# A change to a kernel

A Trainium2 kernel in Tile. Each change is traced through the code before it is run; then its result is given, and at the end why.

## The inputs

The reference program's inputs, by name, type and shape:

~~~text
L0_attn_x: float32 [2, 1024, 256]
L0_attn_Wq: float32 [256, 256]
L0_attn_bq: float32 [256]
L0_attn_Wk: float32 [256, 64]
L0_attn_bk: float32 [64]
L0_attn_Wv: float32 [256, 64]
L0_attn_bv: float32 [64]
L0_attn_Wo: float32 [256, 256]
L0_attn_bo: float32 [256]
L0_ffn_w_gate: int8 [256, 1024]
L0_ffn_w_up: int8 [256, 1024]
L0_ffn_w_down: int8 [1024, 256]
L0_ffn_s_gate: float32 [1024]
L0_ffn_s_up: float32 [1024]
L0_ffn_s_down: float32 [256]
L1_attn_Wq: float32 [256, 2048]
L1_attn_Wk: float32 [256, 2048]
L1_attn_Wv: float32 [256, 2048]
L1_attn_Wa: float32 [256, 16]
L1_attn_ba: float32 [16]
L1_attn_Wb: float32 [256, 16]
L1_attn_bb: float32 [16]
L1_attn_Wg: float32 [256, 2048]
L1_attn_Wo: float32 [2048, 256]
L1_attn_conv_q_w: float32 [2048, 1, 4]
L1_attn_conv_q_b: float32 [2048]
L1_attn_conv_k_w: float32 [2048, 1, 4]
L1_attn_conv_k_b: float32 [2048]
L1_attn_conv_v_w: float32 [2048, 1, 4]
L1_attn_conv_v_b: float32 [2048]
L1_attn_ln_w: float32 [128]
L1_attn_ln_b: float32 [128]
L1_ffn_up_weight: float32 [1024, 256]
L1_ffn_down_weight: float32 [256, 1024]
L1_ffn_up_scale: float32 [1024]
L1_ffn_down_scale: float32 [256]
L1_ffn_output_scale: float32 [1]
~~~

## The kernel

This version passes the check below. Parts that the changes do not touch are left out, as marked.

~~~python
from contextlib import ExitStack
from functools import partial
from itertools import chain
import numpy as np
import concourse.bass as bass
import concourse.tile as tile
from concourse import mybir
from concourse._compat import with_exitstack
F32 = mybir.dt.float32
F32R = mybir.dt.float32r
I8 = mybir.dt.int8
I32 = mybir.dt.int32
AF = mybir.ActivationFunctionType
ALU = mybir.AluOpType
AX = mybir.AxisListType
PSUM = bass.MemoryType.PSUM
P = 128
B, T, E = 2, 1024, 256
NT = B * T // P
TB = T // P
HQ, HKV, D = 32, 8, 8
G = HQ // HKV
ROW = 32
FF = 1024
NF = FF // P
H, DK, KS = 16, 128, 4
SCALE = DK ** -0.5
HP = 2
NS = H // HP
HT = 512
HC = HT // P
Q = 4
BL = P // Q
SB = BL // 2
U = HP * HC
EPS = 1e-5
NEG = -1e30
def constants():
# ... lines 39 to 43 left out
    cosT = np.tile(np.concatenate([cos, cos], 1).T, (P // D, 1))
    sinT = np.tile(np.concatenate([-sin, sin], 1).T, (P // D, 1))
    causal = np.where(j <= i, 0.0, NEG).astype(np.float32)
    idl = np.broadcast_to(np.eye(SB, dtype=np.float32), (P, SB, SB))
    ib = np.tile(np.eye(BL, dtype=np.float32), (Q, 1))
# ... lines 49 to 59 left out
LEAD, SETTLE = 1.7, 0.28
SPLIT = 0.75
NEXT = 3
DELAY = 7
FSTEP = 3
GBUFS = 3
AHEAD = 4
START = 29
RAW = 4
NORM, NORM_LAST = 'PDAPDAPD', 'DDADADAA'
UNIT, GAP = 120, 10
AT_ROWS, AT_QUERIES, AT_KC, AT_GATE, AT_SCORES = 1, 31, (42, 52), 61, (71, 81)
AT_KEYS, AT_DECAY, AT_TRIANGLE = 91, 113, (131, 141, 146)
AT_BLOCKS, BLOCK_STEP = (44, 52), 3.5
AT_LEVELS = 43, 53, 73, 83, 103, 113, 132, 142
AT_FFN = 24
AT_FINISH, AT_FINISH_LAST, AT_HALF = (41, 51, 101, 111), (31, 41, 71, 76), ((22, 30, 46), (12, 18, 36))
FFN0, FFN1, FFN1_LAST, FFN1_TAIL = 7.6, 22.0, 27.0, 40.0
class Places:
    def __init__(self, te):
        self.te, self.streams, self.count, self.held = te, [], 0, 0
    def add(self, gen, at, base=None, share=None, chain=False):
        self.count += 1
        self.streams.append([at, self.count, gen, at if base is None else base, share, chain])
    def run(self, end, idle=()):
        while True:
# ... lines 86 to 101 left out
class InLine:
    def __init__(self, tc):
        self.tc, self.strict, self.last, self.count = tc, False, None, 0
    def link(self, made):
        if self.strict and self.last is not None:
            self.tc.add_manual_dep(
                made.ins, self.last.ins.name,
                mybir.DependencyInfo(mybir.DependencyClass.NoSync, mybir.DependencyReason.DATA), reason="order",
            )
        self.last = made
        self.count += 1
        return made
def delta_rule(
    tc, a, w1d, xs, ident, load_tokens, store_tokens, mm3, sub_low, rsqrt, layernorm, open_pool, gx, gates, halves,
    before, out, up_scale, down_scale, te,
):
    nc = tc.nc
    left, cols, right, outer = ExitStack(), ExitStack(), ExitStack(), ExitStack()
# ... lines 120 to 124 left out
    dram = left.enter_context(tc.tile_pool(name="ddram", bufs=2, space=bass.MemoryType.DRAM))
    ps_p = open_pool(left, "ps_p", "left", 2, PSUM)
    ps_m = open_pool(left, "ps_m", "left", 2, PSUM)
    def open_late():
        pools["late"] = open_pool(right, "dlate", "right", 2)
        pools["w"] = open_pool(outer, "dw", "right")
        for name, bufs in (("c", 2), ("t", 1), ("l", 1)):
            pools[name] = open_pool(right, "ps_" + name, "right", bufs, PSUM)
    def load(src, shape, name, dtype=F32):
        t = cst.tile(shape, dtype, name=name, tag=name)
        nc.sync.dma_start(out=t, in_=src)
        return t
    def half_tile(pool, tag, bufs):
        return pool.tile([P, HT], F32, name=tag, tag=tag, bufs=bufs)
    def bank(pool, tag, name):
        return pool.tile([P, HT], F32, name=name, tag=tag)
    def q4(t):
        return t.rearrange("p (c t) -> p c t", t=P)
    cw = load(a["conv_w"], [P, 3, H, KS], "cw")
    cb = load(a["conv_b"], [P, 3, H], "cb")
    lnw = load(a["ln_w"], [P, 1], "lnw")
    lnb = load(a["ln_b"], [P, 1], "lnb")
    nc.vector.tensor_scalar(lnw, lnw, -0.5, None, ALU.mult)
    nc.vector.tensor_scalar(lnb, lnb, 0.5, None, ALU.mult)
    X = cst.tile([3 * BL, 2 * U, 2 * BL], F32, name="X", tag="X")
    nc.gpsimd.memset(X, 0.0)
    lo = cst.tile([P, 2 * U, BL], F32, name="lo", tag="lo")
    dt = cst.tile([P, 2 * U, BL], F32, name="dt", tag="dt")
# ... lines 153 to 155 left out
    halos = cst.tile([P, 3, H, KS - 1], F32, name="halos", tag="halos")
    ends = cst.tile([P, 3, H, KS - 1], F32, name="ends", tag="ends")
    def decay(hi, hd, which, tag):
        t = half_tile(early if tag == "da" else pools["w"], tag, 2)
        nc.sync.dma_start(out=t, in_=halves[hi]["dec"][which, hd].partition_broadcast(P))
        return t
    def weights(m, s):
        w = []
        for part in range(2):
            pool, name = pools["w"] if m == "g" else x2, f"w{m}{part}"
            t = pool.tile([P, 2, HP * P], F32R, name=name, tag=name, bufs=2 if m == "k" else 1)
            nc.sync.dma_start(
                out=t.bitcast(F32),
                in_=w1d[m, part][:, s * HP * P : (s + 1) * HP * P].rearrange("(k p) f -> p k f", p=P),
            )
            w.append(t)
        return w
    st = [dict() for _ in range(B * 2 * NS)]
    state, lines = [None] * NS, Places(te)
    last = B * 2 * NS - 1
    def place(i):
        return divmod(i, NS)
    def project(m, i, h):
        hi, s = place(i)
        if h == 0 and ("w" + m) not in st[i]:
            st[i]["w" + m] = weights(m, s)
        wh, wl = st[i]["w" + m]
        xh, xl = halves[hi]["xh"], halves[hi]["xl"]
        pp = bank(ps_p, "p", "pp")
        hs = slice(h * P, (h + 1) * P)
        for k in range(2):
            mm3(pp, wh[:, k, hs], wl[:, k, hs], xh[:, k, :], xl[:, k, :], k == 0, k == 1)
        return pp
    def carry(n):
        nc.gpsimd.memset(ends[:, n], 0.0)
        for d in range(1, KS):
            part = early.tile([P, H, KS - 1], F32, name="part", tag="tmp")
            w = cw[:, n, :, KS - 1 - d : KS - d].to_broadcast([P, H, d])
            nc.gpsimd.tensor_mul(part[:, :, 0:d], halos[:, n, :, KS - 1 - d :], w)
            nc.gpsimd.tensor_add(ends[:, n, :, 0:d], ends[:, n, :, 0:d], part[:, :, 0:d])
    def conv(m, i, h, bufs, pp):
        hi, s = place(i)
        n, hd = "qkv".index(m), s * HP + h
        acc = half_tile(early if m == "k" else conv_pool, m, bufs)
        with tc.high_priority():
            nc.scalar.activation(
                acc, pp, AF.Identity, bias=cb[:, n, hd : hd + 1], scale=cw[:, n, hd, KS - 1 : KS]
            )
            if hi % 2 == 0:
                nc.scalar.copy(halos[:, n, hd, :], pp[:, HT - KS + 1 :])
            for d in range(1, KS):
                nc.vector.scalar_tensor_tensor(
                    acc[:, d:], pp[:, 0 : HT - d], cw[:, n, hd, KS - 1 - d : KS - d], acc[:, d:], ALU.mult, ALU.add
                )
        if hi % 2:
            if s == 0 and h == 0:
                carry(n)
            nc.vector.tensor_add(acc[:, 0 : KS - 1], acc[:, 0 : KS - 1], ends[:, n, hd, :])
        nc.scalar.activation(acc, acc, AF.Silu)
        st[i][m, h] = acc
    def keys(i, t0):
        hi, s = place(i)
        col = halves[hi]["col"]
        pps = [project("k", i, h) for h in range(HP)]
        if i < last:
            st[i + 1]["wk"] = weights("k", place(i + 1)[1])
        for h in range(HP):
            conv("k", i, h, 10, pps[h])
        yield t0 + AT_DECAY - AT_KEYS
        lt = early.tile([P, U, P], F32, name="lt", tag="lt", bufs=5)
        st[i]["lt"] = lt
        nc.gpsimd.memset(lt[:, :, 0:1], 0.0)
        for h in range(HP):
            hd = s * HP + h
            dec = decay(hi, hd, 0, "da")
            d1 = early.tile([P, HC, P], F32, name="d1", tag="raw", bufs=RAW)
            nc.gpsimd.affine_select(
                d1, col[:, :, hd].unsqueeze(2).to_broadcast([P, HC, P]),
                pattern=[[0, HC], [1, P]], compare_op=ALU.is_equal, fill=0.0, base=0, channel_multiplier=-1,
            )
            e = half_tile(early, "at", 10)
            nc.vector.tensor_tensor_scan(e, dec, d1.rearrange("p c t -> p (c t)"), 0.0, ALU.mult, ALU.add)
            st[i]["at", h] = e
        for h in range(HP):
            yield t0 + AT_TRIANGLE[h] - AT_KEYS
            e, k = st[i]["at", h], st[i]["k", h]
            pkk = bank(ps_m, "m", "pkk")
            for c in range(HC):
                t = slice(c * P, (c + 1) * P)
                te.link(nc.tensor.matmul(pkk[:, t], lhsT=k[:, t], rhs=k[:, t], start=True, stop=True))
            nc.vector.scalar_tensor_tensor(
                lt[:, h * HC : (h + 1) * HC, 1:P], q4(pkk)[:, :, 1:P], SCALE, q4(e)[:, :, 0 : P - 1],
                ALU.mult, ALU.mult,
            )
        yield t0 + AT_TRIANGLE[2] - AT_KEYS
        n = i % 2
        if n == 0:
            st[i]["d1"] = dram.tile([Q, 2 * U, BL, BL], F32, name="d1_", tag="d1_")
        else:
            st[i]["d1"] = st[i - 1]["d1"]
        for q in range(Q):
            r = slice(q * BL, (q + 1) * BL)
            nc.sync.dma_start(
                out=st[i]["d1"][q, n * U : (n + 1) * U].rearrange("u j t -> j u t"), in_=lt[r, :, r]
            )
    def split_block(i):
        t = early.tile([P, 2 * SB * SB], F32, name="ll", tag="ll", bufs=1)
        b = lambda n: t[:, n * SB * SB : (n + 1) * SB * SB].rearrange("p (j t) -> p j t", t=SB)
        return b(0), b(1), t
    def blocks(i, psum):
        NB = Q * 2 * U
        ll, tt, dd = split_block(i)
        d1 = st[i]["d1"]
# ... lines 269 to 281 left out
        for j in range(SB - 1):
            n, m = j + 1, SB - 1 - j
            tmp = early.tile([P, 64], F32, name="tmp", tag="tmp")
# ... lines 285 to 291 left out
        d2_ = dram.tile([2, Q, 2 * U, SB, SB], F32, name="d2_", tag="d2_")
# ... lines 293 to 303 left out
    def levels(i, psum):
        dd = st[i]["dd"]
# ... lines 306 to 311 left out
        n0 = early.tile([P, 2 * U, BL], F32, name="n0", tag="tt", bufs=1)
        nc.vector.scalar_tensor_tensor(
            n0, p0, -1.0, ib.unsqueeze(1).to_broadcast([P, 2 * U, BL]), ALU.mult, ALU.add
        )
        yield AT_LEVELS[1]
        px = bank(*psum, "px").rearrange("p (u t) -> p u t", t=BL)
        with tc.high_priority():
            for v in range(2 * U):
                for r in quarter:
                    te.link(nc.tensor.matmul(px[r, v, :], lhsT=dt[r, v, :], rhs=n0[r, v, :], start=True, stop=True))
        nc.scalar.copy(X[0 : 3 * BL, :, 0:BL], px[0 : 3 * BL])
        nc.scalar.copy(X[quarter[1], :, BL : 2 * BL], px[quarter[1]])
        nc.vector.transpose(dd.rearrange("p u t -> p (u t)"), px.rearrange("p u t -> p (u t)"))
        for n in range(2):
            for r in quarter:
                nc.scalar.copy(st[i + n]["lt"][r, :, r], dd[r, n * U : (n + 1) * U])
        yield AT_LEVELS[2]
        b0, b1, b2, b3 = [slice(q * BL, (q + 1) * BL) for q in range(Q)]
        A, Z = slice(0, 64), slice(64, 128)
        us = [(n * U + u, st[i + n]["lt"], u) for n in range(2) for u in range(U)]
        p1 = bank(*psum, "p1").rearrange("p (u t) -> p u t", t=BL)
        with tc.high_priority():
            for v, lt, u in us:
                te.link(nc.tensor.matmul(p1[b1, v, :], lhsT=lt[b0, u, b1], rhs=X[b0, v, 0:BL], start=True, stop=True))
                te.link(nc.tensor.matmul(p1[b3, v, :], lhsT=lt[b2, u, b3], rhs=X[b2, v, 0:BL], start=True, stop=True))
        n1 = early.tile([P, 2 * U, BL], F32, name="n1", tag="tt", bufs=1)
        for r in (b1, b3):
            nc.scalar.activation(n1[r], p1[r], AF.Copy, scale=-1.0)
        yield AT_LEVELS[3]
        p2 = bank(*psum, "p2").rearrange("p (u t) -> p u t", t=BL)
# ... lines 342 to 351 left out
        for n in range(2):
# ... lines 353 to 357 left out
            n3 = early.tile([P, U, 64], F32, name="n3", tag="n3", bufs=1)
# ... lines 359 to 364 left out
            nc.scalar.copy(st[i + n]["lt"][A, :, Z], p4[A])
    def pair(m, i):
        pps = [project(m, i, h) for h in range(HP)]
        for h in range(HP):
            conv(m, i, h, 4, pps[h])
    def key_rows(i, h):
        k, e = st[i]["k", h], st[i]["at", h]
        pk = bank(ps_m, "m", "pk")
        for c in range(HC):
            t = slice(c * P, (c + 1) * P)
            te.link(nc.tensor.transpose(pk[:, t], k[:, t], ident))
        kc = conv_pool.tile([P, HC, P], F32, name="kc", tag="kc", bufs=4)
        nc.vector.scalar_tensor_tensor(
            kc, q4(pk), -SCALE, q4(e)[:, :, P - 1 : P].to_broadcast([P, HC, P]), ALU.mult, ALU.mult
        )
        st[i]["kc", h] = kc
    def scores(i, h):
        e, k, q = st[i]["at", h], st[i]["k", h], st[i]["q", h]
        pkq = bank(ps_m, "m", "pkq")
        for c in range(HC):
            t = slice(c * P, (c + 1) * P)
            te.link(nc.tensor.matmul(pkq[:, t], lhsT=k[:, t], rhs=q[:, t], start=True, stop=True))
        nc.vector.scalar_tensor_tensor(e, pkq, -SCALE, e, ALU.mult, ALU.mult)
    def decays(i):
        hi, s = place(i)
        st[i]["dg"] = [decay(hi, s * HP + h, 1, "dg") for h in range(HP)]
    def decayed(i, h):
        q, k, gs = st[i]["q", h], st[i]["k", h], st[i]["dg"][h]
        nc.gpsimd.tensor_mul(q4(k)[:, :, 1:P], q4(k)[:, :, 1:P], q4(gs)[:, :, 0 : P - 1])
        nc.gpsimd.tensor_mul(q, q, gs)
    def gate(i):
        pps = [project("g", i, h) for h in range(HP)]
        for h in range(HP):
            g = half_tile(pools["late"], "gt", 5)
            nc.scalar.activation(g, pps[h], AF.Tanh, scale=0.5)
            st[i]["gt", h] = g
    def others(i):
        pair("v", i)
        yield AT_QUERIES
        pair("q", i)
        for h in range(HP):
            yield AT_KC[h]
            key_rows(i, h)
        if i > 0:
            yield AT_GATE
            decays(i)
            gate(i)
        for h in range(HP):
            yield AT_SCORES[h]
            scores(i, h)
            if i > 0:
                decayed(i, h)
    def rest_of_first():
        decays(0)
        for h in range(HP):
            decayed(0, h)
        yield AT_GATE
        gate(0)
    def finish(i, o, m, chunks, places):
        hi, s = place(i)
        if s == 0:
            halves[hi]["x"] = load_tokens(pools["late"], hi * HC, HC)
        x = halves[hi]["x"]
        if chunks[0] == 0:
            st[i]["wo"] = []
            for part in range(2):
                t = pools["late"].tile([P, HP, E], F32R, name=f"wo{part}", tag=f"wo{part}", bufs=1)
                nc.sync.dma_start(
                    out=t.bitcast(F32),
                    in_=w1d["o", part][s * HP * P : (s + 1) * HP * P, :].rearrange("(h p) e -> p h e", p=P),
                )
                st[i]["wo"].append(t)
        wo = st[i]["wo"]
        c1, nc_ = chunks[0], len(chunks)
        t1 = slice(c1 * P, (c1 + nc_) * P)
        rs, nb = m[:, :, 2], m[:, :, 3]
        rsqrt(rs, m[:, :, 1], m[:, :, 4], m[:, :, 5], EPS * SCALE * SCALE, nc.gpsimd if i < last else None)
        nc.vector.scalar_tensor_tensor(nb, m[:, :, 0], -1.0, rs, ALU.mult, ALU.mult)
        for c in chunks:
            for h in range(HP):
                n = (c - c1) * HP + h
                oc, r1 = o[:, c, h, :], rs[:, n : n + 1]
                how = (NORM if i < last else NORM_LAST)[n]
                if how == "A":
                    nc.scalar.activation(oc, oc, AF.Identity, bias=nb[:, n : n + 1], scale=r1)
                else:
                    eng = nc.gpsimd if how == "P" else nc.vector
                    eng.tensor_scalar(oc, oc, m[:, n, 0:1], r1, ALU.subtract, ALU.mult)
        ys = []
        for h in range(HP):
            yield places[h]
            pt = bank(pools["t"], "t", "pt")[:, 0 : nc_ * P]
            for c in chunks:
                te.link(nc.tensor.transpose(pt[:, (c - c1) * P : (c - c1 + 1) * P], o[:, c, h, :], ident))
            y = half_tile(pools["late"], "y", 1)[:, 0 : nc_ * P]
            nc.scalar.activation(pt, pt, AF.Identity, bias=lnb, scale=lnw)
            nc.vector.scalar_tensor_tensor(y, st[i]["gt", h][:, t1], 1.0, pt, ALU.add, ALU.mult)
            yh = pools["late"].tile([P, HT], F32R, name="yh", tag="yh", bufs=2)[:, 0 : nc_ * P]
            yl = pools["late"].tile([P, HT], F32R, name="yl", tag="yl", bufs=2)[:, 0 : nc_ * P]
            (nc.gpsimd.tensor_copy if i < last else nc.scalar.copy)(yh, y)
            sub_low(nc.gpsimd if i < last else nc.vector, yl, y, yh)
            ys.append((yh, yl))
        for c0 in range(0, nc_, 2):
            yield places[2 + c0 // 2]
            pf = bank(pools["t"], "t", "pf").rearrange("p (c e) -> p c e", e=E)
            for c in range(2):
                for h in range(HP):
                    t = slice((c0 + c) * P, (c0 + c + 1) * P)
                    yh, yl = ys[h]
                    mm3(pf[:, c, :], yh[:, t], yl[:, t], wo[0][:, h, :], wo[1][:, h, :], h == 0, h == HP - 1)
            xc = x[:, c1 + c0 : c1 + c0 + 2, :]
            nc.vector.tensor_add(xc, pf, xc)
            if s == NS - 1:
                layernorm(gx, x, c1 + c0, 2)
                halves[hi]["done"] = c1 + c0 + 2
        if s == NS - 1 and hi < 2 * B - 1:
            store_tokens(xs, hi * HC, x)
    def recur(i):
        hi, s = place(i)
        ge = halves[hi]["ge"]
        M = state[s] if hi % 2 else None
        lt = st[i]["lt"]
        o = pools["late"].tile([P, HC, HP, P], F32, name="o", tag="o")
        m = pools["late"].tile([P, HC * HP, 6], F32, name="om", tag="om")
        def moments(c):
            for h in range(HP):
                st6 = pools["late"].tile([P, 6], F32, name="ost", tag="ost")
# ... lines 492 to 501 left out
        for c in range(HC):
# ... lines 503 to 511 left out
            prs = pools["late"].tile([P, HP * P], F32, name="prs", tag="prs")
            with tc.high_priority():
                nc.scalar.copy(prs, pr[:, 0 : HP * P])
            if c:
                yield 3 * GAP * c + 2
                moments(c - 1)
            yield 3 * GAP * c + GAP
            pw = bank(pools["c"], "c", "pw")
            for h in range(HP):
                r = slice(h * P, (h + 1) * P)
                te.link(nc.tensor.matmul(pw[:, r], lhsT=lt[:, h * HC + c, :], rhs=prs[:, r], start=True, stop=True))
            wc = pools["late"].tile([P, HP * P], F32, name="wc", tag="wc")
            with tc.high_priority():
                nc.scalar.copy(wc, pw[:, 0 : HP * P])
            yield 3 * GAP * c + 2 * GAP
            Mn = None
            if hi % 2 == 0 or c < HC - 1:
                pm = bank(pools["c"], "c", "pm")
                keep = dict(tag="S", bufs=NS) if c == HC - 1 else dict(tag="M")
                Mn = pools["late"].tile([P, HP * P], F32, name="M", **keep)
                for h in range(HP):
                    r = slice(h * P, (h + 1) * P)
                    te.link(nc.tensor.matmul(pm[:, r], lhsT=st[i]["kc", h][:, c, :], rhs=wc[:, r], start=True, stop=True))
                for h in range(HP):
                    r = slice(h * P, (h + 1) * P)
                    with tc.high_priority():
                        if M is None:
                            nc.vector.tensor_copy(Mn[:, r], pm[:, r])
# ... lines 540 to 552 left out
            M = Mn
            yield 3 * GAP * (c + 1) + (2 if c == HC - 1 else 0)
        state[s] = M
        moments(HC - 1)
    def raws(dtype=F32):
        return early.tile([P, KS - 1 + HT], dtype, name="raw", tag="raw", bufs=RAW)[:, 0:HT]
    def last_ffn():
        def ring(tag, shape, dtype=F32R, pool=early):
            bufs = {"k": 10, "at": 10, "lt": 5}.get(tag, 2)
            return pool.tile(shape, dtype, name="s" + tag, tag=tag, bufs=bufs)
# ... lines 563 to 576 left out
        parts.append([raws(F32R) for _ in range(2)])
# ... lines 578 to 581 left out
        ends = 2 * B - 1
        pieces = [(hi, 0, HC) for hi in range(ends)] + [(ends, c, HC // 2) for c in range(0, HC, HC // 2)]
        for j, (hi, c0, nc_) in enumerate(pieces):
# ... lines 585 to 598 left out
            for n in range(0, nc_, 2):
# ... lines 600 to 610 left out
                for k in range(2):
                    sub_low(nc.vector, xl[k][:, t], pt[:, k, :], xh[:, k, t])
                yield 0.5
            po = [bank(pools["l"], "l", "po")[:, w_], bank(ps_m, "m", "po")[:, w_]]
            for f in range(NF + 1):
                if f < NF:
                    ph = bank(ps_p, "p", "ph")[:, w_]
                    for k in range(2):
                        w = up[2 * k + f // 4][:, f % 4 * P : (f % 4 + 1) * P]
                        te.link(nc.tensor.matmul(ph, lhsT=w, rhs=xh[:, k, w_], start=(k == 0), stop=False))
                        te.link(nc.tensor.matmul(ph, lhsT=w, rhs=xl[k][:, w_], start=False, stop=(k == 1)))
                    h, (hh, hl) = hs[f % 2][:, w_], [parts[f % 3][i][:, w_] for i in range(2)]
                    nc.scalar.activation(h, ph, AF.Relu, scale=up_scale[:, f : f + 1])
                    nc.vector.tensor_copy(hh, h)
                    sub_low(nc.vector if f % 2 == 0 else nc.gpsimd, hl, h, hh)
                    yield 0.86 * nc_ / HC
                if f > 0:
                    g = f - 1
# ... lines 629 to 635 left out
            for d in range(2):
                nc.scalar.activation(ys[d][:, w_], po[d], AF.Copy, scale=down_scale[:, d : d + 1])
            for n in range(0, nc_, 2):
                pt = bank(ps_p, "p", "pt").rearrange("p (c e) -> p c e", e=E)
# ... lines 640 to 648 left out
    def drain(g):
        for _ in g:
            pass
    for i in range(-AHEAD, last + 1):
        te.strict = i >= 0
        t = i * UNIT
        if i == -2:
            drain(blocks(0, (ps_m, "m")))
            drain(before)
        if i == -1:
            drain(keys(3, 0))
            drain(levels(0, (ps_m, "m")))
            open_late()
        if i < -1:
            lines.add(keys(i + AHEAD, 0), t)
        elif i >= 0 and i + AHEAD <= last:
            lines.add(keys(i + AHEAD, AT_KEYS), t + AT_KEYS, t)
        if i == -2:
            lines.add(others(0), t)
        elif i == -1:
            lines.add(rest_of_first(), t)
        elif 0 <= i < last:
            lines.add(others(i + 1), t + AT_ROWS, t)
        if i >= 0:
            lines.add(recur(i), t, chain=True)
            if i % 2 == 0 and i + 2 <= last:
                lines.add(blocks(i + 2, (pools["l"], "l")), t + AT_BLOCKS[0], t)
            if i % 2 == 1 and i + 1 <= last:
                lines.add(levels(i + 1, (pools["l"], "l")), t + AT_LEVELS[0], t)
        hi, s = place(i + AHEAD + 1)
        if s == 0 and 0 < hi < 2 * B:
            lines.add(gates(hi, raws, (ps_m, "m")), t, share=3.1)
        if i == -AHEAD:
            lines.add(before, t, share=FFN0)
        if i == START:
            ffn1 = last_ffn()
# ... lines 685 to 698 left out
def tile_two_layers(ctx: ExitStack, tc: tile.TileContext, a, out):
    nc = tc.nc
    te = InLine(tc)
    const = ctx.enter_context(tc.tile_pool(name="const", bufs=1))
    drams = ctx.enter_context(tc.tile_pool(name="drams", bufs=1, space=bass.MemoryType.DRAM))
    xs = drams.tile([B * T, E], F32, name="xs", tag="xs")
    def load(pool, src, shape, dtype=F32, name=None, eng=None):
        t = pool.tile(shape, dtype, name=name, tag=name)
        (eng or nc.sync).dma_start(out=t, in_=src)
        return t
    def load_row(pool, src, n, name):
        t = pool.tile([P, n], F32, name=name, tag=name)
        nc.scalar.dma_start(out=t, in_=src.partition_broadcast(P))
        return t
    def sub_low(eng, lo, full, hi):
        eng.tensor_sub(lo, full, hi)
    ident = load(const, a["c_ident"], [P, P], name="ident")
    def load_tokens(pool, n, count, bufs=1, tag="xtok"):
        t = pool.tile([P, count, E], F32, name="xtok", tag=tag, bufs=bufs)
        nc.sync.dma_start(out=t, in_=xs[n * P : (n + count) * P, :].rearrange("(n p) e -> p n e", p=P))
        return t
    def store_tokens(dst, n, t):
        nc.sync.dma_start(out=dst[n * P : (n + t.shape[1]) * P, :].rearrange("(n p) e -> p n e", p=P), in_=t)
# ... lines 722 to 735 left out
    def layernorm(pool, x, t0, n, tag="ln"):
        m = pool.tile([P, n, 11], F32, name=tag, tag=tag)
        for i in range(n):
            nc.vector.bn_stats(m[:, i, 5:11], x[:, t0 + i, :])
            nc.vector.bn_aggr(m[:, i, 0:2], m[:, i, 5:11])
        rsqrt(m[:, :, 2], m[:, :, 1], m[:, :, 3], m[:, :, 4])
        for i in range(n):
            nc.vector.tensor_scalar(
                x[:, t0 + i, :], x[:, t0 + i, :], m[:, i, 0:1], m[:, i, 2:3], ALU.subtract, ALU.mult
            )
    def transpose_split(psum, tag, x, hi, lo, n, col):
        pt = psum.tile([P, 2, 2 * P], F32, name="pt", tag=tag)
        for k in range(2):
            for i in range(2):
                te.link(nc.tensor.transpose(pt[:, k, i * P : (i + 1) * P], x[:, n + i, k * P : (k + 1) * P], ident))
        nc.scalar.copy(hi[:, :, col : col + 2 * P], pt)
        sub_low(nc.vector, lo[:, :, col : col + 2 * P], pt, hi[:, :, col : col + 2 * P])
    def mm3(out, lhi, llo, rhi, rlo, k0=True, k1=True):
        te.link(nc.tensor.matmul(out, lhsT=lhi, rhs=rhi, start=k0, stop=False))
        te.link(nc.tensor.matmul(out, lhsT=lhi, rhs=rlo, start=False, stop=False))
        te.link(nc.tensor.matmul(out, lhsT=llo, rhs=rhi, start=False, stop=k1))
    def after(later, earlier):
        tc.add_manual_dep(
            later.ins, earlier.ins.name,
            mybir.DependencyInfo(mybir.DependencyClass.NoSync, mybir.DependencyReason.DATA), reason="order",
        )
    anchor = {}
    w1d = {}
    def split_weights(pool):
        for m in "kqvgo":
            for part in range(2):
                shape = [H * P, E] if m == "o" else [E, H * P]
                w1d[m, part] = drams.tile(shape, F32, name=f"w1{m}{part}", tag=f"w1{m}{part}")
        pieces = [(m, c, k) for c in range(0, H * P, 256) for m in "kqvgo" for k in range(2)]
        loaded = []
        def view(t, m, c, k):
            return t[c + k * P : c + (k + 1) * P, :] if m == "o" else t[k * P : (k + 1) * P, c : c + 256]
        split = []
        for n in range(len(pieces) + 2):
            if n < len(pieces):
                f = pool.tile([P, 256], F32, name="wf", tag="wf", bufs=2)
                after(nc.sync.dma_start(out=f, in_=view(a["w1" + pieces[n][0]], *pieces[n])), anchor["mm"])
                loaded.append(f)
            if 0 < n <= len(pieces):
                f = loaded[n - 1]
                hi = pool.tile([P, 256], F32R, name="wfh", tag="wfh", bufs=2)
                lo = pool.tile([P, 256], F32R, name="wfl", tag="wfl", bufs=2)
# ... lines 783 to 791 left out
    def open_pool(group, name, side, bufs=1, space=bass.MemoryType.SB):
        return group.enter_context(tc.tile_pool(name=name, bufs=bufs, side=side, space=space))
    halves = [dict() for _ in range(2 * B)]
    def gates(hi, raw, psum):
        hv = halves[hi]
        xh = hv["xh"] = gx.tile([P, 2, HT], F32R, name="x2h", tag="x2h")
        xl = hv["xl"] = gx.tile([P, 2, HT], F32R, name="x2l", tag="x2l")
        col = hv["col"] = gx.tile([P, HC, H], F32, name="col", tag="col")
        ge = hv["ge"] = gx.tile([P, H, HC], F32, name="ge", tag="ge")
        dec = hv["dec"] = drams.tile([2, H, HT], F32, name=f"dec{hi}", tag=f"dec{hi}")
        bank = lambda name: psum[0].tile([P, HT], F32, name=name, tag=psum[1])
# ... lines 803 to 817 left out
        nc.scalar.activation(ab, pab, AF.Sigmoid, bias=bab)
# ... lines 819 to 838 left out
        te.link(nc.tensor.matmul(pe, lhsT=ones, rhs=dg.rearrange("h g c -> h (g c)"), start=True, stop=True))
# ... lines 840 to 842 left out
    gx = open_pool(ctx, "gx", "right", 2)
    small = gx.tile([P, 2 * NF], F32, name="small", tag="small", bufs=1)
    bab, zero, down_scale, up_scale = small[0 : 2 * H, 0:1], small[:, 1:2], small[:, 2:4], small[:, NF:]
# ... lines 846 to 851 left out
    ones = gx.tile([H, P], F32, name="ones", tag="ones", bufs=1)
    nc.vector.memset(ones, 1.0)
    toks = open_pool(l0, "toks", "right")
    x = toks.tile([P, NT, E], F32, name="x", tag="x")
# ... lines 856 to 858 left out
    dram = keep.enter_context(tc.tile_pool(name="adram", bufs=1, space=bass.MemoryType.DRAM))
# ... lines 860 to 864 left out
    NW = 704
    wsrc = a["wqkv"].rearrange("(k p) f -> p k f", p=P)
    xsrc = a["xT"].rearrange("(k p) t -> p k t", p=P)
    def load_x(b, half):
        cols = slice(b * T + half * 512, b * T + half * 512 + 512)
        xf = work.tile([P, 2, 512], F32, name="xf", tag="xf", bufs=1)
        xh = gx.tile([P, 2, HT], F32R, name="x2h", tag="x2h")
        xl = gx.tile([P, 2, HT], F32R, name="x2l", tag="x2l")
# ... lines 873 to 880 left out
    whi = wat.tile([P, 2, NW], F32R, name="whi", tag="whi")
    wlo = wat.tile([P, 2, NW], F32R, name="wlo", tag="wlo")
    nc.gpsimd.dma_start(out=whi, in_=wsrc)
    for k in range(2):
        wf = work2.tile([P, NW], F32, name="wf", tag="es", bufs=4)
# ... lines 886 to 888 left out
    rope = wat.tile([P, 2, T], F32, name="rope", tag="rope")
# ... lines 890 to 894 left out
    masks = wat.tile([P, 2, P], F32R, name="masks", tag="masks")
    nc.gpsimd.dma_start(out=masks, in_=a["c_mask"])
    ident_4, mask_k = masks[:, 0, :].unsqueeze(1).to_broadcast([P, G, P]), masks[:, 1, :]
    NKT = 3
    kTs = [big.tile([P, G, T], F32R, name=f"kT{i}", tag=f"kT{i}") for i in range(NKT)]
    zo = wat.tile([P, P], F32, name="zo", tag="zo")
    nc.vector.memset(zo, 0.0)
    pat = load(wat, a["c_pat"], [P, G], name="pat", eng=nc.scalar)
    qds = [[dram.tile([4, G, ROW, T], F32, name=f"qd{b}{i}", tag=f"qd{b}{i}") for i in range(2)] for b in range(B)]
    ads = [[dram.tile([4, G, ROW, T], F32, name=f"ad{b}{i}", tag=f"ad{b}{i}") for i in range(2)] for b in range(B)]
    kds = [dram.tile([HKV, 3 * D, T], F32, name=f"kd{b}", tag=f"kd{b}") for b in range(B)]
    def clear_rows(b, m):
        nc.scalar.dma_start(
            out=qds[b][m][:, :, 3 * D :, :].rearrange("k g r (n t) -> (k g) r n t", t=P),
            in_=zo.unsqueeze(1).to_broadcast([P, TB, P]),
        )
    clear_rows(0, 0)
    def clear_keys(t, copy):
        for g in range(G):
            copy(t[:, g, :], pat[:, g : g + 1].to_broadcast([P, T]))
    clear_keys(kTs[0], nc.scalar.copy)
    vaugs = [big.tile([P, TB, HKV, ROW], F32, name=f"vaug{i}", tag=f"vaug{i}") for i in range(B)]
# ... lines 917 to 919 left out
    NMX = 3
    mxs = [wat.tile([P, TB, TB // 2, G], F32, name=f"mx{i}", tag=f"mx{i}") for i in range(NMX)]
    for t in mxs:
        nc.gpsimd.memset(t, -3e38)
    def project(b, m, half, xs):
        xh, xl = xs
        c0, nr = m * P, (P, P, 64)[m]
        c = slice(half * 512, half * 512 + 512)
        tt = []
        pp = ps_s.tile([P, 2, 512], F32, name="pp", tag="s")
        for r in range(2):
            w0 = c0 + r * 320
            for k in range(2):
                n = P if r else nr
                mm3(pp[0:n, r, :], whi[:, k, w0 : w0 + n], wlo[:, k, w0 : w0 + n],
                    xh[:, k, :], xl[:, k, :], k == 0, k == 1)
            t = work.tile([P, 512], F32, name="t", tag="t", bufs=4)
            nc.vector.scalar_tensor_tensor(
                t[0:nr], pp[0:nr, r, :], bqk[0:nr, 2 * m + r : 2 * m + r + 1], rope[0:nr, r, c], ALU.add, ALU.mult
            )
            tt.append(t)
        if m == 2:
            if half == 0:
                pool, tag, bufs = (work2, "es", 4) if b == 0 else (work, "xf", 1)
                vts[b] = pool.tile([P, 2, 512], F32, name="vt", tag=tag, bufs=bufs)
            nc.scalar.activation(vts[b][:, half, :], pp[:, 1, :], AF.Identity, bias=bqk[:, 5:6])
        t = tt[0]
        eng = nc.vector if b == 0 and m != 1 else nc.gpsimd
        eng.tensor_add(t[0:nr], t[0:nr], tt[1][0:nr])
        hi = work.tile([P, 512], F32R, name="hi", tag="hi")
        lo = work.tile([P, 512], F32R, name="lo", tag="lo")
        nc.scalar.copy(hi[0:nr], t[0:nr])
        sub_low(eng, lo[0:nr], t[0:nr], hi[0:nr])
        hf, lf = hi.bitcast(F32), lo.bitcast(F32)
        if m < 2:
            for s, src in enumerate((hf, hf, lf)):
                nc.sync.dma_start(
                    out=qds[b][m][:, :, s * D : s * D + D, c].rearrange("k g r t -> (k g) r t"), in_=src
                )
        else:
            for s, src in enumerate((hf, lf, hf)):
                nc.sync.dma_start(out=kds[b][:, s * D : s * D + D, c], in_=src[0:64, :])
    def values(b, half):
        pv = ps_e.tile([P, 4, P], F32, name="pv", tag="e")
        for i in range(4):
            te.link(nc.tensor.transpose(pv[:, i, :], vts[b][:, half, i * P : (i + 1) * P], ident))
        nc.vector.tensor_copy(
            vaugs[b][:, half * 4 : half * 4 + 4, :, 0:D], pv[:, :, 64:P].rearrange("p i (h d) -> p i h d", d=D)
        )
    def maxima(b, kv):
        kT = kTs[(b * HKV + kv) % NKT]
        qd = qds[b][kv // 4][kv % 4].rearrange("g r t -> (g r) t")
        qT = big.tile([P, T], F32R, name="qT", tag="qT", bufs=3)
# ... lines 973 to 981 left out
        for it in range(TB):
            q_ = qT[:, it * P : (it + 1) * P]
            for j0 in range(0, it + 1, 2):
                n = min(2, it + 1 - j0)
                ps = ps_s.tile([P, 2, 512], F32, name="ps", tag="s")
# ... lines 987 to 1001 left out
    def settle(b, kv):
        kT, qT, mx = settling.pop((b, kv))
        nm = work.tile([P, TB, G], F32, name="nm", tag="nm")
        nc.vector.tensor_reduce(nm, mx.rearrange("p t j g -> p t g j"), AX.X, ALU.max, negate=True)
        mp = work.tile([P, G, 2, TB], F32, name="mp", tag="mp")
# ... lines 1007 to 1009 left out
        pt = ps_e.tile([64, P], F32, name="pt", tag="e")
        te.link(nc.tensor.transpose(pt, mp.rearrange("p g s t -> p (g s t)"), ident))
        mr = work.tile([64, P], F32R, name="mr", tag="mr", bufs=1)
# ... lines 1013 to 1019 left out
    def attend(b, kv, done):
        qT, kT = ready.pop((b, kv))
        for ih in range(2):
            av = ps_av.tile([P, 512], F32, name="av", tag="av")
            njb = 4 * ih + 4
            for jb in range(njb):
                i0 = max(jb * P, ih * 512)
                w = (ih + 1) * 512 - i0
                es = work2.tile([P, G, 512], F32, name="es", tag="es", bufs=4)
                exps = []
                n = 512 // w
                for g0 in range(0, G, n):
                    ps = ps_e.tile([P, 512], F32, name="ps", tag="e")
# ... lines 1033 to 1051 left out
    def weigh(b, kv, ih, jb, av, es, i0, w, n, done, exps=None):
# ... lines 1053 to 1060 left out
        if jb == njb - 1:
            avs = work2.tile([P, 512], F32, name="avs", tag="avs", bufs=1)
# ... lines 1063 to 1067 left out
    def heads_out(b, m, ih, last):
        c = slice(ih * 512, (ih + 1) * 512)
        ad = ads[b][m][:, :, :, c]
        if ih == 0:
            yTs[b, m] = work2.tile([P, T], F32, name="yT", tag="yT")
        yT = yTs[b, m][:, c]
        rd = work2.tile([P, 512], F32, name="rd", tag="rd", bufs=1)
# ... lines 1075 to 1078 left out
        else:
            den = work2.tile([64, P], F32, name="den", tag="den", bufs=1)
# ... lines 1081 to 1085 left out
    def residual(b):
        if b == 0:
            wout["w"] = load(wout_pool, a["wo0"].rearrange("(k p) f -> p k f", p=P), [P, 2, E], name="wo0")
            wout["b"] = load_row(wout_pool, a["bo"], E, "bo")
        after(nc.sync.dma_start(
            out=x[:, b * TB : (b + 1) * TB, :],
            in_=a["x"][b * T : (b + 1) * T, :].rearrange("(n p) e -> p n e", p=P),
        ), anchor["mm"])
        for n in range(TB):
            nc.gpsimd.tensor_add(x[:, b * TB + n, :], x[:, b * TB + n, :], wout["b"])
    def layer_out(b, ih):
        for n in range(4 * ih, 4 * ih + 4):
            po = ps_e.tile([P, E], F32, name="po", tag="e")
            for k in range(2):
                te.link(nc.tensor.matmul(
                    po, lhsT=yTs[b, k][:, n * P : (n + 1) * P], rhs=wout["w"][:, k, :], start=(k == 0), stop=(k == 1)
                ))
            nc.vector.tensor_add(x[:, b * TB + n, :], po, x[:, b * TB + n, :])
        layernorm(gx, x, b * TB + 4 * ih, 4)
# ... lines 1105 to 1144 left out
                def done(ih, b=b, kv=kv):
                    if kv % 4 == 3:
                        heads_out(b, kv // 4, ih, b == B - 1 and kv == HKV - 1 and ih == 1)
                    if kv == HKV - 1:
                        late.append([DELAY, b, ih])
# ... lines 1150 to 1159 left out
    def open_ffn(group):
        wfp = open_pool(group, "wffn", "right")
        tiles = []
        for name, shape in (("w_gate", [P, 2, FF]), ("w_up", [P, 2, FF]), ("w_down", [P, NF, E])):
            t = wfp.tile(shape, F32R, name=name, tag=name)
# ... lines 1165 to 1168 left out
        half, both = [wfp.tile([P, NF], F32, name=name, tag=name) for name in ("half", "both")]
# ... lines 1170 to 1175 left out
        def new(tag, shape, bufs, dtype=F32):
            return pool.tile(shape, dtype, name=tag, tag=tag, bufs=bufs)
        def block(n):
# ... lines 1179 to 1183 left out
            po = [ps_o.tile([P, E], F32, name="po", tag="o") for _ in range(2)]
            for f in range(NF + 2):
                if f < NF:
                    ph = ps_h.tile([P, 2, 2 * P], F32, name="ph", tag="h")
# ... lines 1188 to 1227 left out
        def run(blocks):
            for n in blocks:
                yield from block(n)
        gpool = open_pool(gate_group, "graw", "right", GBUFS)
        def gate0():
            return gates(0, lambda t=F32: gpool.tile([P, HT], t, name="graw", tag="graw"), (ps_h, "h"))
# ... lines 1234 to 1270 left out
    keep.close()
    def rest():
        yield from ffn0(range(TB, NT, 2))
        ffn_group.close()
        l0.close()
    delta_rule(
        tc, a, w1d, xs, ident, load_tokens, store_tokens, mm3, sub_low, rsqrt, layernorm, open_pool, gx, gates, halves,
        rest(), out, up_scale, down_scale, te,
    )
def kernel(**inp):
    import concourse.bacc as bacc
    from concourse.bass_utils import run_bass_kernel_spmd
    def cols(v):
        return v.reshape(-1, P).T
    def words(v):
        return np.ascontiguousarray(v).view(np.int32)
    def turned(w):
        s = w.shape
        w = w.reshape(s[:-1] + (-1, 2, D // 2))
        return np.concatenate([w[..., 1:2, :], w[..., 0:1, :]], axis=-2).reshape(s)
    l0 = lambda n: np.asarray(inp["L0_" + n])
    l1 = lambda n: np.asarray(inp["L1_" + n])
    x = l0("attn_x").reshape(B * T, E)
    wq, wk = l0("attn_Wq"), l0("attn_Wk")
    bq, bk = l0("attn_bq"), l0("attn_bk")
    pad = lambda v: np.concatenate([v, v])
    arrays = {
        "x": x,
        "xT": x.T,
        "wqkv": np.concatenate([wq, wk, turned(wq), turned(wk), l0("attn_Wv")], axis=1),
        "bqk": np.stack([bq[:P], turned(bq)[:P], bq[P:], turned(bq)[P:], pad(bk), np.concatenate([turned(bk), l0("attn_bv")])], axis=1),
        "wo0": l0("attn_Wo"),
        "bo": l0("attn_bo"),
        "w_gate": words(l0("ffn_w_gate")),
        "w_up": words(l0("ffn_w_up")),
        "w_down": words(l0("ffn_w_down")),
        "s_gate": cols(l0("ffn_s_gate")),
        "s_up": cols(l0("ffn_s_up")),
        "s_down": l0("ffn_s_down"),
        "w1q": l1("attn_Wq"),
        "w1k": l1("attn_Wk"),
        "w1v": l1("attn_Wv"),
        "w1g": l1("attn_Wg"),
        "w1o": l1("attn_Wo"),
        "wab": np.concatenate([l1("attn_Wa"), l1("attn_Wb")], axis=1),
        "bab": np.concatenate([l1("attn_ba"), l1("attn_bb")]).reshape(2 * H, 1),
        "conv_w": np.stack([l1(f"attn_conv_{m}_w").reshape(H, P, KS) for m in "qkv"]).transpose(2, 0, 1, 3),
        "conv_b": np.stack([l1(f"attn_conv_{m}_b").reshape(H, P) for m in "qkv"]).transpose(2, 0, 1),
        "ln_w": l1("attn_ln_w").reshape(P, 1),
        "ln_b": l1("attn_ln_b").reshape(P, 1),
        "up": l1("ffn_up_weight").T,
        "dn": l1("ffn_down_weight").T,
        "up_s": cols(l1("ffn_up_scale")),
        "dn_s": cols(l1("ffn_down_scale")),
        "out_s": l1("ffn_output_scale"),
    }
    arrays.update(constants())
    nc = bacc.Bacc("TRN2", target_bir_lowering=False, num_devices=1)
    feed, aps = {}, {}
    for name, v in arrays.items():
        v = np.ascontiguousarray(v)
        feed["in_" + name] = v
        aps[name] = nc.dram_tensor("in_" + name, v.shape, mybir.dt.from_np(v.dtype), kind="ExternalInput").ap()
    out = nc.dram_tensor("out_0", (B * T, E), F32, kind="ExternalOutput").ap()
    with tile.TileContext(nc, schedule_with_timeline_sim=True) as tc:
        tile_two_layers(tc, aps, out)
    r = run_bass_kernel_spmd(nc, [feed], core_ids=[0])
    return r.results[0]["out_0"].reshape(B, T, E)
~~~

## The check

Each version is built for the chip and then run in the instruction-level simulator with its race detector on. The run must end, and the outputs must be finite and agree with the reference within bounds. A version can fail by a data race, a semaphore race, a deadlock, NaN or inf, wrong values, a read of memory that it has not written, or a refusal by the build. The simulator fills memory that was never written with NaN and refuses most reads of bytes that still belong to an earlier tile. Tile gives a tile its slot at its first write; tiles of one tag take their slots in the order in which the code first writes them, while other ready work may be reordered; a deadlock over slots is found when the kernel is built.

## Change 1, to the kernel above

~~~diff
--- before.py
+++ after.py
@@ -68,9 +68,9 @@
 RAW = 4
 NORM, NORM_LAST = 'PDAPDAPD', 'DDADADAA'
 UNIT, GAP = 120, 10
-AT_ROWS, AT_QUERIES, AT_KC, AT_GATE, AT_SCORES = 1, 31, (42, 52), 61, (71, 81)
+AT_ROWS, AT_QUERIES, AT_KC, AT_GATE, AT_GATE_ROWS, AT_SCORES = 1, 31, (42, 52), 61, 70.5, (71, 81)
 AT_KEYS, AT_DECAY, AT_TRIANGLE = 91, 113, (131, 141, 146)
-AT_BLOCKS, BLOCK_STEP = (44, 52), 3.5
+AT_BLOCKS, BLOCK_STEP = (44, 52), 2.2
 AT_LEVELS = 43, 53, 73, 83, 103, 113, 132, 142
 AT_FFN = 24
 AT_FINISH, AT_FINISH_LAST, AT_HALF = (41, 51, 101, 111), (31, 41, 71, 76), ((22, 30, 46), (12, 18, 36))
@@ -113,7 +113,7 @@
         return made
 def delta_rule(
     tc, a, w1d, xs, ident, load_tokens, store_tokens, mm3, sub_low, rsqrt, layernorm, open_pool, gx, gates, halves,
-    before, out, up_scale, down_scale, te,
+    before, out, up_scale, down_scale, te, after,
 ):
     nc = tc.nc
     left, cols, right, outer = ExitStack(), ExitStack(), ExitStack(), ExitStack()
@@ -171,7 +171,7 @@
             w.append(t)
         return w
     st = [dict() for _ in range(B * 2 * NS)]
-    state, lines = [None] * NS, Places(te)
+    state, lines, copied = [None] * NS, Places(te), []
     last = B * 2 * NS - 1
     def place(i):
         return divmod(i, NS)
@@ -204,7 +204,7 @@
             if hi % 2 == 0:
                 nc.scalar.copy(halos[:, n, hd, :], pp[:, HT - KS + 1 :])
             for d in range(1, KS):
-                nc.vector.scalar_tensor_tensor(
+                made = nc.vector.scalar_tensor_tensor(
                     acc[:, d:], pp[:, 0 : HT - d], cw[:, n, hd, KS - 1 - d : KS - d], acc[:, d:], ALU.mult, ALU.add
                 )
         if hi % 2:
@@ -213,6 +213,7 @@
             nc.vector.tensor_add(acc[:, 0 : KS - 1], acc[:, 0 : KS - 1], ends[:, n, hd, :])
         nc.scalar.activation(acc, acc, AF.Silu)
         st[i][m, h] = acc
+        return made
     def keys(i, t0):
         hi, s = place(i)
         col = halves[hi]["col"]
@@ -220,7 +221,7 @@
         if i < last:
             st[i + 1]["wk"] = weights("k", place(i + 1)[1])
         for h in range(HP):
-            conv("k", i, h, 10, pps[h])
+            taps = conv("k", i, h, 10, pps[h])
         yield t0 + AT_DECAY - AT_KEYS
         lt = early.tile([P, U, P], F32, name="lt", tag="lt", bufs=5)
         st[i]["lt"] = lt
@@ -234,7 +235,9 @@
                 pattern=[[0, HC], [1, P]], compare_op=ALU.is_equal, fill=0.0, base=0, channel_multiplier=-1,
             )
             e = half_tile(early, "at", 10)
-            nc.vector.tensor_tensor_scan(e, dec, d1.rearrange("p c t -> p (c t)"), 0.0, ALU.mult, ALU.add)
+            after(
+                nc.vector.tensor_tensor_scan(e, dec, d1.rearrange("p c t -> p (c t)"), 0.0, ALU.mult, ALU.add), taps
+            )
             st[i]["at", h] = e
         for h in range(HP):
             yield t0 + AT_TRIANGLE[h] - AT_KEYS
@@ -324,7 +327,9 @@
         nc.vector.transpose(dd.rearrange("p u t -> p (u t)"), px.rearrange("p u t -> p (u t)"))
         for n in range(2):
             for r in quarter:
-                nc.scalar.copy(st[i + n]["lt"][r, :, r], dd[r, n * U : (n + 1) * U])
+                (nc.gpsimd.tensor_copy if n else nc.scalar.copy)(
+                    st[i + n]["lt"][r, :, r], dd[r, n * U : (n + 1) * U]
+                )
         yield AT_LEVELS[2]
         b0, b1, b2, b3 = [slice(q * BL, (q + 1) * BL) for q in range(Q)]
         A, Z = slice(0, 64), slice(64, 128)
@@ -393,15 +398,19 @@
         nc.gpsimd.tensor_mul(q4(k)[:, :, 1:P], q4(k)[:, :, 1:P], q4(gs)[:, :, 0 : P - 1])
         nc.gpsimd.tensor_mul(q, q, gs)
     def gate(i):
-        pps = [project("g", i, h) for h in range(HP)]
+        st[i]["pg"] = [project("g", i, h) for h in range(HP)]
+    def gate_rows(i):
         for h in range(HP):
             g = half_tile(pools["late"], "gt", 5)
-            nc.scalar.activation(g, pps[h], AF.Tanh, scale=0.5)
+            made = nc.scalar.activation(g, st[i]["pg"][h], AF.Tanh, scale=0.5)
+            if copied:
+                after(made, copied[-1])
             st[i]["gt", h] = g
     def others(i):
-        pair("v", i)
-        yield AT_QUERIES
-        pair("q", i)
+        if i != 1:
+            pair("v", i)
+            yield AT_QUERIES
+            pair("q", i)
         for h in range(HP):
             yield AT_KC[h]
             key_rows(i, h)
@@ -409,6 +418,8 @@
             yield AT_GATE
             decays(i)
             gate(i)
+            yield AT_GATE_ROWS
+            gate_rows(i)
         for h in range(HP):
             yield AT_SCORES[h]
             scores(i, h)
@@ -418,8 +429,12 @@
         decays(0)
         for h in range(HP):
             decayed(0, h)
-        yield AT_GATE
+        for m in "vq":
+            pair(m, 1)
+    def gate_of_first():
         gate(0)
+        yield GAP
+        gate_rows(0)
     def finish(i, o, m, chunks, places):
         hi, s = place(i)
         if s == 0:
@@ -457,8 +472,9 @@
             for c in chunks:
                 te.link(nc.tensor.transpose(pt[:, (c - c1) * P : (c - c1 + 1) * P], o[:, c, h, :], ident))
             y = half_tile(pools["late"], "y", 1)[:, 0 : nc_ * P]
-            nc.scalar.activation(pt, pt, AF.Identity, bias=lnb, scale=lnw)
-            nc.vector.scalar_tensor_tensor(y, st[i]["gt", h][:, t1], 1.0, pt, ALU.add, ALU.mult)
+            with tc.high_priority():
+                nc.scalar.activation(pt, pt, AF.Identity, bias=lnb, scale=lnw)
+                nc.vector.scalar_tensor_tensor(y, st[i]["gt", h][:, t1], 1.0, pt, ALU.add, ALU.mult)
             yh = pools["late"].tile([P, HT], F32R, name="yh", tag="yh", bufs=2)[:, 0 : nc_ * P]
             yl = pools["late"].tile([P, HT], F32R, name="yl", tag="yl", bufs=2)[:, 0 : nc_ * P]
             (nc.gpsimd.tensor_copy if i < last else nc.scalar.copy)(yh, y)
@@ -522,7 +538,7 @@
                 te.link(nc.tensor.matmul(pw[:, r], lhsT=lt[:, h * HC + c, :], rhs=prs[:, r], start=True, stop=True))
             wc = pools["late"].tile([P, HP * P], F32, name="wc", tag="wc")
             with tc.high_priority():
-                nc.scalar.copy(wc, pw[:, 0 : HP * P])
+                copied.append(nc.scalar.copy(wc, pw[:, 0 : HP * P]))
             yield 3 * GAP * c + 2 * GAP
             Mn = None
             if hi % 2 == 0 or c < HC - 1:
@@ -622,7 +638,7 @@
                     h, (hh, hl) = hs[f % 2][:, w_], [parts[f % 3][i][:, w_] for i in range(2)]
                     nc.scalar.activation(h, ph, AF.Relu, scale=up_scale[:, f : f + 1])
                     nc.vector.tensor_copy(hh, h)
-                    sub_low(nc.vector if f % 2 == 0 else nc.gpsimd, hl, h, hh)
+                    sub_low(nc.vector if f % 2 == 0 or hi == ends else nc.gpsimd, hl, h, hh)
                     yield 0.86 * nc_ / HC
                 if f > 0:
                     g = f - 1
@@ -666,9 +682,11 @@
         if i == -2:
             lines.add(others(0), t)
         elif i == -1:
-            lines.add(rest_of_first(), t)
+            rest_of_first()
         elif 0 <= i < last:
             lines.add(others(i + 1), t + AT_ROWS, t)
+        if i == 0:
+            lines.add(gate_of_first(), t + AT_ROWS)
         if i >= 0:
             lines.add(recur(i), t, chain=True)
             if i % 2 == 0 and i + 2 <= last:
@@ -1275,7 +1293,7 @@
         l0.close()
     delta_rule(
         tc, a, w1d, xs, ident, load_tokens, store_tokens, mm3, sub_low, rsqrt, layernorm, open_pool, gx, gates, halves,
-        rest(), out, up_scale, down_scale, te,
+        rest(), out, up_scale, down_scale, te, after,
     )
 def kernel(**inp):
     import concourse.bacc as bacc
~~~

### Trace

1. Hunks in order.
- Constants: `AT_GATE_ROWS` = 70.5 is new; `BLOCK_STEP` goes from 3.5 to 2.2.
- `delta_rule` takes `after`; `copied` is a new list.
- `conv` returns its last vector tap; `keys` orders each scan after `taps`.
- `levels`: the diagonal copies of the second `lt` move to GpSimd.
- `gate` is split. `st[i]["pg"]` keeps two PSUM tiles of `ps_p` tag "p" across a yield, and `gate_rows` does the Tanh, ordered after `copied[-1]`.
- `others(1)` skips the v and q pairs; `rest_of_first` does them and is called directly; `gate_of_first` is new.
- `finish`: two operations become high priority.
- `recur`: the `wc` copy is recorded.
- `last_ffn`: `sub_low` is on VectorE when `hi == ends`.
- The call passes `after`.

2. Names. `after` is defined in `tile_two_layers` before the call and uses `.ins` of both arguments; engine calls return such objects, since `link` uses `made.ins`. In `conv`, `made` is set by `for d in range(1, KS)`, d = 1..3, so it always exists. `pair` ignores the return value. In `last_ffn`, `ends = 2 * B - 1` is an integer that hides the tile, so `hi == ends` compares integers. All names resolve.

3. Scan after taps. In `keys`, `taps` is the tap of h = 1, emitted before the yield to `AT_DECAY`; the scan comes later on the same VectorE. Does the tap need the scan? It needs `pp` and the Identity activation, both earlier. The edge points backwards in emission, so edges alone close no cycle.

4. GpSimd copies in `levels`. Operands are `lt[r, :, r]` and `dd[r, ...]`, both SBUF; `dd` is written by the vector transpose out of `px`. GpSimd never touches PSUM here. Later matmuls read `lt`, and Tile tracks that dependency between engines. Legal.

5. Direct `rest_of_first()` at i = -1. `decays(0)` needs `pools["w"]`, opened by `open_late()` in the same trip, before the call. `decayed(0, h)` needs q(0) and k(0) after `scores(0, h)`. `others(0)` was added at t = -240 and its last place is offset 81, that is -159, before -120. The body of `run` and its call are left out, but the earlier form also needed these by -120.

6. Pairs v and q of unit 1. `weights("v", 1)` uses `x2`; `halves[0]["xh"]` exists, since `keys(1)` used it. Tags v and q have 4 slots: units 0 and 1 take 2 + 2. v(2) comes at i = 1, after `recur(0)`. `key_rows(1)` at i = 0 needs k(1) and e(1), made at i = -3; `scores(1)` needs q(1), now made earlier. Nothing is unwritten.

7. `gate_of_first` at i = 0: `gate(0)` is at 1 and takes both "p" slots (`ps_p` has `bufs` 2); `gate_rows(0)` is at 11. `copied[-1]` is then the c = 0 copy, emitted at place 10. Does anything ask for a "p" slot in 1..11? `keys(4)` starts at 91, and `others(1)` no longer does its pairs. No printed stream does, so the Tanh frees the slots. Closed by `if i != 1`.

8. Middle trip, i = 10: `others(11)` does `pair("v")` at 1, `pair("q")` at 31, `gate(11)` at 61, rows at 70.5. `recur(10)` emits the pw matmul and `wc` copy for c at 30c + 10: 10, 40, 70, 100. So `copied[-1]` at 70.5 is the copy of c = 2. Both "p" banks are held from 61 until that Tanh. `keys(14)` asks for "p" at 91, later. `gates` uses `ps_m`; `blocks` and `levels` use `pools["l"]`; `finish` uses "t". Nothing in the window asks for "p".

9. Last trips, with the closing FFN. `last_ffn` contains `ph = bank(ps_p, "p", "ph")[:, w_]` and `pt = bank(ps_p, "p", "pt")`: the same pool, the same tag, two slots. It is created at `if i == START`, START = 29, while `last` = 31. Gates still run alongside: `others(30)` at i = 29 and `others(31)` at i = 30 (`0 <= i < last`).

10. In which trip does its main loop overlap? Its `po` holds `pools["l"]`, with one buffer, over many yields, and `levels(30)` uses that bank from 29·120 + 43 to 29·120 + 142, that is i = 30 place 22. With `AT_FFN = 24` the loop plausibly starts at i = 30 place 24. The add call (lines 685 to 698) is left out, so this start is inferred. It still covers `gate(31)` at place 61 of i = 30.

11. Rate: each yield of a full piece is 0.86, and most f have two. If `FFN1 = 22.0` is a share per UNIT of 120, a step is about 0.86 · 120 / 22 = 4.7 places, so about one `ph` tile falls between 61 and 70. `run` is left out, so the exact placing, and what its `idle` and `held` do, is not seen.

12. What happens to such a `ph`? Its first matmul needs a "p" slot, and both belong to `st[31]["pg"]`. They are released after `nc.scalar.activation(g, st[i]["pg"][h], AF.Tanh, scale=0.5)`. That is ordered by `after(made, copied[-1])` behind the c = 2 `wc` copy of `recur(30)`. That copy reads `pw`, whose matmuls are emitted at place 70, after `ph`. `te.strict` is true for i >= 0, so `link` puts every matmul behind `self.last`: pw stands behind ph.

13. The cycle: ph matmul → slot → Tanh → wc copy → pw matmul → ph matmul. Does priority help? No; each edge is a real condition for scheduling. In the earlier code the Tanh followed the projections in one segment without a yield, and needed no later matmul, so the slots came free. This closes as a deadlock over slots, provided that an FFN step is placed in the window.

14. Remaining places. In `finish`, high priority keeps dependencies: pt transposes, activation, then y. The activation's PSUM in-place write is fp32, and VectorE has one PSUM input there. `sub_low` on VectorE for the last piece has SBUF operands. `BLOCK_STEP` 2.2 shortens `blocks`: its printed start is 44 and its second part is at 52; its yields are left out. `gt` with 5 slots keeps its order: 0, 1, 2. `wg` with one buffer: `gate(1)` loads after the matmuls of `gate(0)`. No fault appears.

15. Weighing: no data hazard was found, since Tile orders the conflicting accesses that it sees. The one serious finding is the two `ps_p` banks held across places 61 to 70.5 while the last FFN takes the same tag, with a Tanh tied to a later matmul. It would be found when the kernel is built, before any value is computed. The uncertainty is only in the unseen placing of the FFN steps. The forecast is a deadlock.

Verdict before the run: it deadlocks (chance of passing: 36 in 100).

### Result

The version deadlocked.

~~~text
DeadlockException: Deadlock detected!
Tile wo0_26064 (needed by I-26065, InstDMACopy from kernel.py::447) is waiting for a slot of tag 'wo0' (without tag= or offset=, a tile's tag is its name) of pool 'dlate' (bufs=1); all of that tag's slots are held by wo0_25537.
Tile wo1_26066 (needed by I-26067, InstDMACopy from kernel.py::447) is waiting for a slot of tag 'wo1' (without tag= or offset=, a tile's tag is its name) of pool 'dlate' (bufs=1); all of that tag's slots are held by wo1_25539.
Tile ph_25813 (needed by I-25814, InstMatmult from kernel.py::636) is waiting for a slot of tag 'p' of pool 'ps_p' (bufs=2); all of that tag's slots are held by pp_25793, pp_25800.
Tile sx2l_26305 (needed by I-26306, InstDMACopy from kernel.py::612) is waiting for a slot of tag 'x2l' of pool 'gx' (bufs=2); all of that tag's slots are held by sx2l_25614, sx2l_25993.
If the tiles on a line above must be live at the same time, raise bufs= for their tag or give some of them another tag.
  line 1353, in kernel: with tile.TileContext(nc, schedule_with_timeline_sim=True) as tc:
~~~

## Trying a fix

Steps 9 to 13 found it: `ph_25813` is the closing FFN's tile, and `pp_25793` and `pp_25800` are the gate banks kept across `yield AT_GATE_ROWS`. Trips from `START` on need Tanh emitted with its projections; the other lines report waiting tiles, likely stalled behind this cycle.

~~~diff
--- before.py
+++ after.py
@@ -419,5 +419,6 @@
             decays(i)
             gate(i)
-            yield AT_GATE_ROWS
+            if i <= START:
+                yield AT_GATE_ROWS
             gate_rows(i)
         for h in range(HP):
~~~

Units 30 and 31, emitted in trips 29 and 30, now run gate and Tanh in one segment. Their `copied[-1]` is the c = 1 copy from place 40, so no slot waits for a later matmul. Unit 29 is emitted in trip 28, before `last_ffn` exists. The `gt` tiles are asked for at place 61, as before the change. A second fault in the left-out FFN placing or under `BLOCK_STEP` 2.2 remains possible, but less likely than a pass. Chance of passing: 82 in 100.

The patched version passed the check.

The build and the run pass, which confirms the cycle; the patched version was not run on a chip. The patch cures the fault for the check and gives up the split for units 30 and 31. "Trips from `START` on need Tanh emitted with its projections" says too much for trip 29: `levels(30)` still takes the `pools["l"]` bank after place 61 there, so the closing FFN's main loop likely starts later. The add call is left out.

## Why change 1 failed

The rule is in the code: once `te.strict` is set, `link` keeps matmuls in the order in which they are written, so the release of a slot must not depend on a matmul queued behind the one that wants the slot, unless another slot of its tag comes free. Before the change, `gate` wrote each Tanh in the segment of its projections, with no yield between them and no edge to a `wc` copy. Whatever `last_ffn` asked for next, the slots came free by themselves.

On a chip. The build stops while the instructions are being ordered, so no program exists and nothing reaches a chip.

The trace in hindsight. Steps 9 to 13 decided it, and they hold. The recount agrees: `pw` at 10, 40, 70, 100; `levels(30)` ending at place 22 of i = 30; 0.86 · 120 / 22 = 4.7. Steps 10 and 11 rested on left-out lines, the add call and `run`. The result settles their doubt that a `ph` is placed while a gate holds both slots. The patched version covers units 30 and 31 together, so its pass does not tell which of the two gates it was; step 10 points to unit 31. The trace named no second fault, and none showed.

To carry over. When a change moves the reader of a PSUM tile past a yield and ties it to a later instruction, list every stream that can ask for that tag in the gap, the closing phase included. Then check whether the awaited instruction, or anything that it waits for in turn, stands behind that request in an enforced queue order. Here the awaited `wc` copy does not, but the `pw` matmul that it reads from does.
